# A change to a kernel

A Trainium2 kernel in raw Bass. Each change is traced through the code before it is run; then its result is given, and at the end why.

## The inputs

The reference program's inputs, by name, type and shape:

~~~text
x: float32 [32, 128, 256]
ctx_1024: float32 [32, 128, 256]
L0_xattn_igate_w: float32 [8, 768]
L0_xattn_igate_b: float32 [8]
L0_xattn_fgate_w: float32 [8, 768]
L0_xattn_fgate_b: float32 [8]
L0_xattn_out_w: float32 [256]
L0_ffn_gate_w: float32 [256, 8]
L0_ffn_w1: float32 [8, 256, 1024]
L0_ffn_b1: float32 [8, 1024]
L0_ffn_w2: float32 [8, 1024, 256]
L0_ffn_b2: float32 [8, 256]
~~~

## The kernel

This version passes the check below. Parts that the changes do not touch are left out, as marked.

~~~python
from contextlib import ExitStack
import concourse.bass as bass
from concourse import mybir
ALU = mybir.AluOpType
ACT = mybir.ActivationFunctionType
AX = mybir.AxisListType.X
F32 = mybir.dt.float32
F16 = mybir.dt.float16
BF16 = mybir.dt.bfloat16
I32 = mybir.dt.int32
P = 128
R = 2 * P
# ... lines 13 to 15 left out
W_SCALE = 64.0
class Chain:
    def __init__(self, sem, per_step):
        self.sem, self.per_step, self.base, self.n = sem, per_step, 0, 0
    def begin(self, step):
        self.base, self.n = step * self.per_step, 0
    def inc(self, ins):
        self.n += 1
        ins.then_inc(self.sem, 1)
    def wait(self, eng):
        eng.wait_ge(self.sem, self.base + self.n)
    def link(self, eng, ins):
        self.inc(ins)
        self.wait(eng)
    def end(self):
        assert self.n == self.per_step, (self.n, self.per_step)
def build(nc, x, ctx_in, igate_w, igate_b, fgate_w, fgate_b, out_w, gate_w, w1, b1, w2, b2, out):
    NB, S, D = x.shape
    NH = igate_b.shape[0]
    DH = D // NH
    HG = P // DH
    KC = D // P
    NE, _, F = w1.shape
    FC = F // P
    SB = 4
    NSTEP = NB // SB
    T = NB * S
# ... lines 43 to 45 left out
    NT = (2 * T + NE * (R - 1)) // R
    NL = NT + 2
# ... lines 48 to 52 left out
    HALVES = ((0, 0), (0, 1), (1, 0))
    DVE_NEXT, DVE_GATES, DVE_HERE, DVE_LAST, ACT_NEXT, ACT_HERE, ACT_LAST = 11, 2, 11, 31, 1, 1, 1
# ... lines 55 to 67 left out
    with ExitStack() as ctx:
        def sb(name, shape, dt=F32):
            return ctx.enter_context(nc.sbuf_tensor(name, shape, dt))
        def sem(name):
            return ctx.enter_context(nc.semaphore(name))
        w1s = sb("w1_halves", [P, NE, 2, KC, F], F16)
        w2s = sb("w2_halves", [P, NE, 2, FC, D], F16)
        xbuf = sb("x_slots", [P, 2, SB, D])
        xin = xbuf[:, 0, :, :]
        xres = xbuf[:, 1, :, :]
        ctxb = sb("ctx_slots", [P, SB, D])
        normed = sb("normed", [P, SB, D])
        vaug = sb("v_centred_and_one", [P, 2, SB, NH, DH + 1])
        qkT = sb("q_and_k_halves", [P, 2, SB, 2, 2 * KC, P], F16)
        E = sb("decay_slots", [P, SB, NH, P])
# ... lines 83 to 85 left out
        ident = sb("ident", [P, P])
# ... lines 87 to 91 left out
        gbias = sb("gate_bias_rows", [P, 2, NH])
        wraw = E[0:2 * NH, 0, :, :].rearrange("p a c -> p (a c)")[:, 0:3 * D]
# ... lines 94 to 101 stand in the diff
        tok = sb("token_ids", [P, SB])
        h_flat = sb("routing_work", [P, 5 * SB * NE])
        dl, key, oh1, oh2, dl2 = (
            h_flat[:, n * SB * NE:(n + 1) * SB * NE].rearrange("p (j e) -> p j e", j=SB) for n in range(5))
        rsum, tmp1, tmp2 = dl, key, dl2
        it_rev, it_base, it_tok = dl.bitcast(I32), key[:, 0, :].bitcast(I32), oh1[:, 0, 0:SB].bitcast(I32)
# ... lines 108 to 114 stand in the diff
        lnv = sb("ln_var", [P, SB])
        rs = sb("rstd", [P, SB])
# ... lines 117 to 122 left out
        lsg = sb("log_sigmoid", [P, SB, NH])
# ... lines 124 to 127 left out
        en = sb("exp_minus_max", [P, 2, SB, NH])
# ... lines 129 to 137 left out
        m2 = sb("top2", [P, SB])
        mask = sb("chosen", [P, SB, NE], BF16)
        p2 = sb("exp_top2", [P, SB])
# ... lines 141 to 144 left out
        fill = sb("expert_fill", [P, NE])
        ids_g = sb("ids_for_gather", [P, 4, R // P, 2], I32)
        ids_s = sb("ids_for_scatter", [P, 4, R // P, 2], I32)
        cntf, cnti, ntf, zer, endf = (v_flat[:, 7 * NL + n * NE:7 * NL + (n + 1) * NE] for n in range(5))
        cnti = cnti.bitcast(I32)
        cmpf = Hs[0:1, :, :, :].rearrange("p j h e -> p (j h e)")[:, 0:NL * NE].rearrange(
            "p (t e) -> p t e", e=NE)
        ps_s = ctx.enter_context(nc.psum_tensor("scores", [P, HG, 512], F32))
        ps_h = ctx.enter_context(nc.psum_tensor("pv", [P, 512], F32))
        ps_m = ctx.enter_context(nc.psum_tensor("gate_bank", [P, 512], F32))
        ps_x = ctx.enter_context(nc.psum_tensor("route_bank", [P, 512], F32))
# ... lines 156 to 161 left out
        ps_log = ps_x[:, 0:SB * NE].rearrange("p (j e) -> p j e", j=SB)
        ps_rank = ps_x[:, 64:64 + SB * NE]
# ... lines 164 to 169 stand in the diff
        s_tab = sem("table_written")
        s_wt = sem("gate_w_transposed")
        s_cd = sem("dve_consts")
        s_x = sem("x_in")
        s_xr = sem("x_residual_in")
        s_ctx = sem("ctx_in")
# ... lines 176 to 178 left out
        c_dn = Chain(sem("dve_next"), DVE_NEXT)
        c_dh = Chain(sem("dve_here"), DVE_HERE)
        c_an = Chain(sem("act_next"), ACT_NEXT)
        c_ah = Chain(sem("act_here"), ACT_HERE)
        c_dl = Chain(sem("dve_last"), DVE_LAST)
        c_al = Chain(sem("act_last"), ACT_LAST)
        c_ax = Chain(sem("act_log_f"), 1)
        c_dg = Chain(sem("dve_gates"), DVE_GATES)
# ... lines 187 to 189 left out
        s_vs = sem("v_summed")
# ... lines 191 to 213 left out
        s_s = sem("scores_ready")
        s_cm = sem("c_ready")
        s_pv = sem("pv_ready")
        s_hev = sem("h_in_sbuf")
# ... lines 218 to 221 left out
        s_x1 = sem("x1_ready")
        s_xf = sem("xf_ready")
# ... lines 224 to 230 stand in the diff
        s_mk = sem("chosen_ready")
        s_rk = sem("rank_ready")
# ... lines 233 to 235 left out
        def number(step):
            return step[0] * 2 + step[1]
        def run_steps(eng, prologue, body, epilogue):
            end = NSTEP // 2 - 1
            prologue((0, 0), (0, 1))
            body(None, (0, 0), (0, 1), (1, 0))
            with eng.Fori(0, end - 1) as i:
                body((i, 0), (i, 1), (i + 1, 0), (i + 1, 1))
                body((i, 1), (i + 1, 0), (i + 1, 1), (i + 2, 0))
            body((end - 1, 0), (end - 1, 1), (end, 0), (end, 1))
            body((end - 1, 1), (end, 0), (end, 1), None)
            body((end, 0), (end, 1), None, None)
            epilogue((end, 1))
# ... lines 249 to 262 stand in the diff
                sp.wait_ge(s_tab0, 2)
                sp.sem_inc(s_held, 1)
# ... lines 265 to 273 left out
                def write_scan(step):
                    g = number(step)
                    sp.wait_ge(s_run, g + 1)
                    sp.sem_inc(s_held, 1)
# ... lines 278 to 321 left out
                def body(last, step, nxt, after_next):
# ... lines 323 to 328 left out
                    if last is not None:
                        sp.wait_ge(s_lo, g * SB)
                        sp.sem_inc(s_held, 1)
                        weights(g * 2, 1)
                    sp.wait_ge(s_lo, g * SB + 1)
                    sp.sem_inc(s_held, 1)
# ... lines 335 to 339 left out
                    sp.sem_inc(s_held, 1)
# ... lines 341 to 343 left out
                    if nxt is not None:
                        read_scan(nxt, True, range(2, SB))
                        sp.wait_ge(s_lo, g * SB + 3)
                        sp.sem_inc(s_held, 1)
                        weights(g * 2 + 2, 0)
                    write_x1(step)
# ... lines 350 to 355 stand in the diff
            def _(pool):
                pool.sem_inc(s_rf, 1)
                pool.sem_inc(s_xfo, 16)
                tab0 = stage[:, 0, 0:2 * TB].rearrange("p (n w) -> p n w", w=2)
                pool.iota(tab0[:, :, 0:1].bitcast(I32), [[0, TB]], base=T, channel_multiplier=0).then_inc(s_tab0, 1)
                pool.memset(tab0[:, :, 1:2], 0.0).then_inc(s_tab0, 1)
                pool.memset(ident[:, :], 0.0).then_inc(s_c0, 1)
# ... lines 363 to 365 left out
                pool.affine_select(out=ident[:, :], in_=ident[:, :], compare_op=ALU.not_equal, fill=1.0,
                                   base=0, pattern=[[-1, P]], channel_multiplier=1).then_inc(s_cp, 1)
                pool.affine_select(out=tri[:, :], in_=tri[:, :], compare_op=ALU.is_ge, fill=0.0,
                                   base=0, pattern=[[1, P]], channel_multiplier=-1).then_inc(s_cp, 1)
                pool.affine_select(out=tri_s[:, :], in_=tri_s[:, :], compare_op=ALU.is_ge, fill=0.0,
                                   base=-1, pattern=[[1, P]], channel_multiplier=-1).then_inc(s_cp, 1)
# ... lines 372 to 380 left out
                def masks(step):
                    g = number(step)
                    for j in range(SB):
                        pool.wait_ge(s_e[j], (g + 1) * 16)
                        pool.sem_inc(s_held, 1)
                        pool.affine_select(out=E[:, j, :, :], in_=E[:, j, :, :], compare_op=ALU.is_ge, fill=big,
                                           base=0, pattern=[[0, NH], [1, P]], channel_multiplier=-1).then_inc(s_em, 1)
                def prologue(step, nxt):
                    masks(step)
                def x1_of(step):
# ... lines 391 to 397 left out
                    pool.sem_inc(s_held, 1)
                    pool.tensor_tensor(xres[:, :, :], xres[:, :, :], work[:, :, :], ALU.add).then_inc(s_x1, 1)
                def scatter(step):
                    g = number(step)
                    pool.wait_ge(s_rec, g + 1)
                    pool.sem_inc(s_held, 1)
                    for j in range(SB):
                        for k in range(2):
                            pool.indirect_dma_start(
                                table, bass.IndirectOffsetOnAxis(ap=sloti[:, j, k:k + 1], axis=0),
                                rec[:, j, k, :], None, bounds_check=TABLE - 1,
                                oob_is_err=False).then_inc(s_sc, 16)
                    pool.wait_ge(s_sc, (g + 1) * (2 * SB * 16))
                    pool.sem_inc(s_rf, 1)
                def body(last, step, nxt, after_next):
                    if nxt is not None:
                        masks(nxt)
# ... lines 415 to 424 stand in the diff
                    act.activation(y, ln, ACT.Exp, scale=-0.5).then_inc(done, 1)
                def next_guess(step):
                    c_an.begin(number(step))
                    rsqrt_guess(ve[:, :], lnv[:, :], rs[:, :], c_an, s_ve, s_rs, number(step) + 1)
# ... lines 429 to 432 left out
                def next_normed(step, first):
# ... lines 434 to 438 left out
                    act.wait_ge(s_ctx, (g + 1) * 16)
# ... lines 440 to 451 left out
                def log_sigmoid(step):
                    g = number(step)
                    act.wait_ge(s_na, g + 1)
                    c_ax.begin(g)
                    c_ax.link(act, act.activation(ex1[:, :, :], nabs[:, :, :], ACT.Exp))
                    act.activation(lsg[:, :, :], ex1[:, :, :], ACT.Ln, bias=1.0).then_inc(s_ln, 1)
                    c_ax.end()
                def exp_minus_max(step):
                    g = number(step)
                    act.wait_ge(s_mld, g + 1)
                    for j in range(SB):
                        ins = act.activation(
                            en[:, step[1], j, :].rearrange("p (u k) -> p k u", u=KC),
                            mld[:, j * NH:(j + 1) * NH].rearrange("p (k u) -> p k u", u=KC), ACT.Exp, scale=-1.0)
                    ins.then_inc(s_en, 1)
                def decay(step, j):
# ... lines 468 to 470 left out
                    for c in range(NH):
                        ins = act.activation(E[:, j, c, :], E[:, j, c, :], ACT.Exp, scale=-1.0,
# ... lines 473 to 483 left out
                def h_out(step, j, first=False):
                    g = number(step)
                    act.wait_ge(s_pv, g * SB + j + 1)
# ... lines 487 to 490 left out
                    act.activation(work[:, j, :].rearrange("p (h e) -> p h e", h=NH), h[:, :, 0:DH],
                                   ACT.Square).then_inc(s_hev, 1)
# ... lines 493 to 496 left out
                def x1_guess(step):
                    c_al.begin(number(step))
                    rsqrt_guess(ve[:, :], lnv[:, :], rs[:, :], c_al, s_ve2, s_rs2, number(step) + 1)
                    c_al.end()
                def xf_turned(step, r, last=False):
                    g = number(step)
                    vc = NSTEP if last else g + 3
# ... lines 504 to 527 stand in the diff
                    if nxt is not None:
                        log_sigmoid(nxt)
                    if last is not None:
# ... lines 531 to 567 left out
                def epilogue(step):
                    weights_high(step, 3)
                    x1_guess(step)
                    x1_normed(step, True)
                    xf_turned(step, 0, True)
                    xf_turned(step, 1)
                    second_gate(step)
                run_steps(act, prologue, body, epilogue)
# ... lines 576 to 587 stand in the diff
                    if not first:
                        pe.wait_ge(s_cm, (g - 1) * SB + 1)
                    for c in range(KC):
                        pe.transpose(ps_s[:, j, c * P:(c + 1) * P], normed[:, j, c * P:(c + 1) * P], ident[:, :])
                    for c in range(KC):
                        ins = pe.transpose(ps_s[:, j, (KC + c) * P:(KC + c + 1) * P],
                                           ctxb[:, j, c * P:(c + 1) * P], ident[:, :])
                    ins.then_inc(s_tq, 1)
                def gates(step, first):
# ... lines 597 to 599 left out
                    pe.wait_ge(s_cd, 1)
                    pe.wait_ge(s_ql, g * SB + SB)
                    for j in range(SB):
                        for c in range(2 * KC):
                            for n, (a, b) in enumerate(HALVES):
                                ins = pe.matmul(ps_m[:, j * 2 * NH:(j + 1) * 2 * NH], qkT[:, step[1], j, a, c, :],
# ... lines 606 to 622 left out
                def scores(step, j):
                    g = number(step)
                    pe.wait_ge(s_cm, g * SB + j + 1)
                    for u in range(KC):
                        for n, (a, b) in enumerate(HALVES):
                            for k in range(HG):
                                r = slice(DH * k, DH * k + DH)
                                ins = pe.matmul(ps_s[:, k, u * P:(u + 1) * P], qkT[r, step[1], j, a, KC + u, :],
                                                qkT[r, step[1], j, b, u, :], start=(n == 0), stop=(n == 2))
                    ins.then_inc(s_s, 1)
                def times_v(step, j):
                    g = number(step)
                    pe.wait_ge(s_cm, g * SB + j + 2)
                    pe.wait_ge(s_hev, g * SB + j + 1)
                    for u in range(KC):
                        for k in range(HG):
                            h = u * HG + k
                            ins = pe.matmul(ps_pv[j % 2][:, h * (DH + 1):(h + 1) * (DH + 1)], E[:, j, k * KC + u, :],
                                            vaug[:, step[1], j, h, :], start=True, stop=True)
                    ins.then_inc(s_pv, 1)
# ... lines 643 to 649 stand in the diff
                                               normed[:, 2 * r + j, c * P:(c + 1) * P], ident[:, :])
# ... lines 651 to 661 stand in the diff
                    pe.wait_ge(s_mk, g + 1)
                    chosen = mask[:, :, :].rearrange("p j e -> p (j e)")
                    pe.matmul(ps_rank, tri_s[:, :], chosen, start=True, stop=False)
                    for d in range(1, SB):
                        pe.matmul(ps_rank[:, d * NE:], ones[:, :], chosen[:, 0:(SB - d) * NE], start=False,
                                  stop=(d == SB - 1))
# ... lines 668 to 682 stand in the diff
                    scores(step, 0)
                    scores(step, 1)
# ... lines 685 to 707 left out
                def epilogue(step):
                    turn_xf(step, 0)
                    turn_xf(step, 1)
                    logits(step)
                    ranks(step)
                pe.sem_inc(s_lg, 1)
# ... lines 714 to 740 stand in the diff
                    c.link(dve, dve.scalar_tensor_tensor(out=y, in0=t, scalar=1.5, in1=y, op0=ALU.add, op1=ALU.mult))
                def stats(c, src, parts, mean_var, var_eps, ready):
                    for j in range(SB):
                        c.inc(dve.bn_stats(parts[:, j, :], src[:, j, :]))
                    c.wait(dve)
                    dve.sem_inc(s_held, 1)
                    for j in range(SB):
                        c.inc(dve.bn_aggr(mean_var[:, j, :], parts[:, j, :]))
                    c.wait(dve)
                    dve.tensor_scalar(var_eps[:, :], mean_var[:, :, 1], LN_EPS, None, ALU.add).then_inc(ready, 1)
# ... lines 751 to 754 left out
                def next_norm(step):
                    g = number(step)
                    dve.wait_ge(s_rs, g + 1)
                    refine(c_dn, ve[:, :], rs[:, :], nt1[:, :])
                    dve.scalar_tensor_tensor(out=nb[:, :], in0=mv[:, :, 0], scalar=-1.0, in1=rs[:, :],
                                             op0=ALU.mult, op1=ALU.mult).then_inc(s_nb, 1)
                    c_dn.end()
                def centre_v(step):
                    ctx_h = ctxb[:, :, :].rearrange("p j (h e) -> p (j h) e", h=NH)
                    vs = vsum[:, :, :].rearrange("p j h -> p (j h)")
                    dve.tensor_reduce(vs, ctx_h, AX, ALU.add).then_inc(s_vs, 1)
                    dve.wait_ge(s_vs, number(step) + 1)
                    v = vaug[:, step[1], :, :, :].rearrange("p j h e -> p (j h) e")[:, :, 0:DH]
                    dve.scalar_tensor_tensor(out=v, in0=vs.unsqueeze(2).broadcast_to([P, G, DH]), scalar=-1.0 / DH,
                                             in1=ctx_h, op0=ALU.mult, op1=ALU.add).then_inc(s_vc, 1)
                def q_low(step, j):
                    dve.wait_ge(s_te, number(step) * SB + j + 1)
                    hi, lo = (qkT[:, step[1], j, a, :, :].rearrange("p c t -> p (c t)") for a in range(2))
                    dve.tensor_tensor(lo, ps_s[:, j, :], hi, ALU.subtract).then_inc(s_ql, 1)
                def gate_bias(step):
                    g = number(step)
                    c_dg.begin(g)
                    f = gs[:, :, 1, :]
                    dve.wait_ge(s_gt, g + 1)
                    bias = gbias[:, :, :].rearrange("p a h -> p (a h)").unsqueeze(1).broadcast_to([P, SB, 2 * NH])
                    c_dg.link(dve, dve.scalar_tensor_tensor(
                        out=gs[:, :, :, :].rearrange("p j a h -> p j (a h)"),
                        in0=ps_gate.rearrange("p j a h -> p j (a h)"), scalar=1.0 / W_SCALE, in1=bias,
                        op0=ALU.mult, op1=ALU.add))
                    dve.scalar_tensor_tensor(out=nabs[:, :, :], in0=f, scalar=-1.0, in1=f, op0=ALU.mult,
                                             op1=ALU.min).then_inc(s_na, 1)
# ... lines 786 to 828 left out
                def h_norm(step):
# ... lines 830 to 845 left out
                    dve.tensor_scalar(hv[:, :], hv[:, :], LN_EPS, None, ALU.add).then_inc(s_hve, 1)
                def h_scaled(step):
# ... lines 848 to 853 left out
                    dve.tensor_tensor(sq, h, hy[:, :].unsqueeze(2).broadcast_to([P, G, DH]), ALU.mult).then_inc(s_ho, 1)
# ... lines 855 to 860 left out
                def x1_norm(step):
                    g, c = number(step), c_dl
                    dve.wait_ge(s_rs2, g + 1)
                    dve.scalar_tensor_tensor(out=nb[:, :], in0=mv[:, :, 0], scalar=-1.0, in1=rs[:, :],
# ... lines 865 to 870 stand in the diff
                    c.link(dve, dve.tensor_reduce(m1[:, :], ps_log, AX, ALU.max))
                    c.link(dve, dve.tensor_tensor(dl[:, :, :], ps_log, wide(m1[:, :]), ALU.subtract))
                    c.link(dve, dve.scalar_tensor_tensor(out=key[:, :, :], in0=dl[:, :, :], scalar=0.0,
                                                         in1=revidx[:, :, :], op0=ALU.is_equal, op1=ALU.mult))
# ... lines 875 to 878 left out
                    dve.tensor_reduce(m2[:, :], dl2[:, :, :], AX, ALU.max).then_inc(s_m2, 1)
# ... lines 880 to 884 left out
                    dve.tensor_tensor(mask[:, :, :], oh1[:, :, :], oh2[:, :, :], ALU.add).then_inc(s_mk, 1)
                def records(step):
# ... lines 887 to 896 left out
                    c.wait(dve)
# ... lines 898 to 904 left out
                    c.wait(dve)
                    for k, t in enumerate((tmp1, tmp2)):
                        c.inc(dve.tensor_reduce(slotf[:, :, k], t[:, :, :], AX, ALU.add))
                    c.wait(dve)
                    dve.tensor_copy(sloti[:, :, :], slotf[:, :, :]).then_inc(s_rec, 1)
                    c.end()
# ... lines 911 to 929 stand in the diff
                    c_of(step, 0)
                    if nxt is not None:
# ... lines 932 to 938 left out
                    if nxt is not None:
                        next_a(nxt)
# ... lines 941 to 950 stand in the diff
                    weights_low(step, 2)
                    c_of(step, 3)
# ... lines 953 to 963 left out
                        records(last)
                def epilogue(step):
# ... lines 966 to 976 stand in the diff
            E[:, 2:4, :, :].rearrange("p a c t -> p (a c t)").bitcast(F16),
            qkT[:, 1, :, :, :, :].rearrange("p j w c t -> p (j w c t)"))]
        xh = normed[:, :, :].rearrange("p (a b) d -> p a (b d)", a=2).bitcast(F16).rearrange(
            "p a (w c t) -> p a w c t", w=2, c=KC)
        yo = [x[:, 2 * b:2 * b + 2, :] for x in (ctxb, work) for b in range(2)]
# ... lines 982 to 994 stand in the diff
        s_xh = sem("row_halves")
        s_l1 = sem("layer1_quarter")
# ... lines 997 to 1013 left out
        def run_turns(eng, turn):
            turn(Turn(0, 0), True, NT)
            with eng.Fori(0, LOOP_TURNS) as i:
                for u in range(1, 5):
                    turn(Turn(i, u), False, NT)
            for t in range(4 * LOOP_TURNS + 1, NT + 1):
                turn(Turn(0, t), False, NT - t)
# ... lines 1021 to 1027 stand in the diff
                    if wait is not None:
                        wait()
                    sp.dma_start(dst[:, tr.slot(ahead), :, :],
                                 table[bass.ds(row, R), :].rearrange("(b p) w -> p b w", p=P))\
                      .then_inc(sems[tr.slot(ahead)], 16)
                def turn(tr, first, left):
                    if first:
                        for k in range(4):
                            ids(tr, k, ids_g, s_ig)
                        ids(tr, 0, ids_s, s_is)
                    if left > 4:
                        ids(tr, 4, ids_g, s_ig, lambda: sp.wait_ge(s_gx[tr.slot(0)], tr.landed(0, 2)))
                    if left > 1:
                        ids(tr, 1, ids_s, s_is, None if first else
                            lambda: sp.wait_ge(s_af, tr.t + (FREE0 - 2)))
                run_turns(sp, turn)
                for n in (NT, NT + 1):
                    sp.wait_ge(s_ig[n % 4], (n // 4 + 1) * 16)
# ... lines 1046 to 1054 stand in the diff
                    pool.sem_inc(s_held, 1)
                    for b in range(R // P):
                        pool.indirect_dma_start(xg[:, k, b, :], None, xf_dram,
                                                bass.IndirectOffsetOnAxis(ap=ids_g[:, k, b, 0:1], axis=0),
                                                bounds_check=T - 1, oob_is_err=False).then_inc(s_gx[k], 16)
                def add_rows(tr):
                    k = tr.slot(-1)
                    for b in range(R // P):
                        pool.wait_ge(s_y, tr.t * 2 + (Y0 - 1 + b))
                        pool.sem_inc(s_held, 1)
                        pool.indirect_dma_start(out_rows, bass.IndirectOffsetOnAxis(ap=ids_s[:, k, b, 0:1], axis=0),
                                                yo[k][:, b, :], None, bounds_check=T - 1, oob_is_err=False,
                                                compute_op=ALU.add).then_inc(s_add, 16)
                    pool.wait_ge(s_add, tr.t * (16 * 2))
                    pool.sem_inc(s_af, 1)
                def turn(tr, first, left):
                    if first:
                        for ahead in range(3):
                            gather(tr, ahead)
                    if left > 3:
                        if not first:
                            pool.wait_ge(s_xT, tr.t)
                        gather(tr, 3)
                    if not first:
                        add_rows(tr)
# ... lines 1080 to 1082 left out
            def _(pe):
                def turn_rows(tr, ahead):
                    pe.wait_ge(s_gx[tr.slot(ahead)], tr.landed(ahead, 2))
                    for c in range(KC):
                        for b in range(R // P):
                            ins = pe.transpose(ps_xt[:, c * R + b * P:c * R + b * P + P],
# ... lines 1089 to 1120 left out
                def turn(tr, first, left):
                    if first:
                        turn_rows(tr, 0)
                    else:
                        last = pe.value_load(exi[0:1, bass.ds(tr.t - 1, 1)], min_val=0, max_val=NE - 1)
                    if left > 0:
                        expert = pe.value_load(exi[0:1, bass.ds(tr.t, 1)], min_val=0, max_val=NE - 1)
                        pe.wait_ge(s_xh, tr.t + 1)
                        if left > 1:
                            turn_rows(tr, 1)
                        layer1(tr, expert, first)
                    if not first:
                        pe.wait_ge(s_y, tr.t * 2 + (Y0 - 4))
                        layer2(tr, last)
                run_turns(pe, turn)
            @block.scalar
            def _(act):
                act.wait_ge(s_tl, 2)
                def turn(tr, first, left):
                    if not left > 0:
                        return
                    expert = act.value_load(exi[0:1, bass.ds(tr.t, 1)], min_val=0, max_val=NE - 1)
                    for q in range(4):
                        if not first:
                            act.wait_ge(s_hh, tr.t * 4 + (q - 3))
                        act.wait_ge(s_l1, tr.t * 4 + (q + 1))
                        for n in range(FQ):
                            f = q * FQ + n
                            ins = act.activation(hf[:, f * R:(f + 1) * R], ps_s[:, q, n * R:(n + 1) * R],
                                                 ACT.Gelu, bias=b1T[:, bass.ds(expert, 1), f], scale=1.0 / W_SCALE)
                        ins.then_inc(s_ge, 1)
                run_turns(act, turn)
# ... lines 1153 to 1182 stand in the diff
                    dve.wait_ge(s_xT, tr.t + (ahead + 1))
                    src = ps_xt[:, :].rearrange("p (c t) -> p c t", c=KC)
                    hi, lo = (xh[:, tr.slot(ahead) % 2, w, :, :] for w in range(2))
                    dve.tensor_copy(hi, src).then_inc(s_xhi, 1)
                    dve.wait_ge(s_xhi, tr.t + (ahead + 1))
                    dve.tensor_tensor(lo, src, hi, ALU.subtract).then_inc(s_xh, 1)
                def split_gelu(tr, q):
                    dve.wait_ge(s_ge, tr.t * 4 + (q + 1))
                    src = hf[:, q * FQ * R:(q + 1) * FQ * R].rearrange("p (c t) -> p c t", c=FQ)
                    hi, lo = (hh[tr.slot(0) % 2][:, a, q * FQ:(q + 1) * FQ, :] for a in range(2))
                    dve.tensor_copy(hi, src).then_inc(s_hhi, 1)
                    dve.wait_ge(s_hhi, tr.t * 4 + (q + 1))
                    dve.tensor_tensor(lo, src, hi, ALU.subtract).then_inc(s_hh, 1)
# ... lines 1196 to 1208 left out
                def turn(tr, first, left):
                    if first:
                        split_rows(tr, 0)
                    else:
                        expert = dve.value_load(exi[0:1, bass.ds(tr.t - 1, 1)], min_val=0, max_val=NE - 1)
                    if left > 1:
                        if not first:
                            dve.wait_ge(s_l1, tr.t * 4)
                        split_rows(tr, 1)
                    if left > 0:
                        if not first:
                            dve.wait_ge(s_l2, tr.t + (L20 - 1))
                        for q in range(4):
                            split_gelu(tr, q)
                    if not first:
                        gate_rows(tr, expert)
# ... lines 1225 to 1242 left out
~~~

## The check

Each version is built for the chip and then run in the instruction-level simulator with its race detector on. The run must end, and the outputs must be finite and agree with the reference within bounds. A version can fail by a data race, a semaphore race, a deadlock, NaN or inf, wrong values, a read of memory that it has not written, or a refusal by the build. The simulator fills memory that was never written with NaN and refuses most reads of bytes that still belong to an earlier tile.

## Change 1, to the kernel above

~~~diff
--- before.py
+++ after.py
@@ -94,8 +94,9 @@
         wgr = E[:, 2, 0, 0:6 * KC * NH].rearrange("p (c o) -> p c o", c=3 * KC)
         graw = E[:, 3, 0, 0:2 * NH].rearrange("p (a h) -> p a h", a=2)
         b1raw = E[0:NE * FC, 1, 0, :]
+        gwr = E[:, 3, 1, 0:KC * NE].rearrange("p (k e) -> p k e", k=KC)
         wg = sb("gate_w_halves", [P, 2, 2 * KC, 2 * NH], F16)
-        gw = sb("router_w", [P, KC, NE])
+        gw = sb("router_w_halves", [P, 2, KC, NE], F16)
         b1T = sb("b1_turned", [P, NE, FC])
         revidx = sb("rev_index", [P, SB, NE])
         ebase = sb("expert_base", [P, NE])
@@ -108,7 +109,10 @@
         v_flat = vaug[0:1, :, :, :, :].rearrange("p a j h e -> p (a j h e)")
         exf, pastf, rowf, jf, it_j, rowi, exi = (v_flat[:, n * NL:(n + 1) * NL] for n in range(7))
         it_j, rowi, exi = (a.bitcast(I32) for a in (it_j, rowi, exi))
-        xT = ctxb[:, :, :].rearrange("p j (c t) -> p j c t", c=KC)
+        xT = ctxb[:, :, :].rearrange("p j d -> p (j d)").bitcast(F16).rearrange(
+            "p (w j c t) -> p w j c t", w=2, j=SB, c=KC)
+        b2r = qkT[:, 0, :, :, :, :].rearrange("p j w c t -> p (j w c t)").bitcast(F32).rearrange(
+            "p (e d) -> p e d", e=NE)
         st = sb("bn_parts", [P, SB, 6])
         mv = sb("mean_var", [P, SB, 2])
         ve = sb("var_eps", [P, SB])
@@ -164,6 +168,10 @@
         ps_tot = ps_x[:, 128:128 + NE]
         s_held = sem("held")
         s_const = sem("const_in")
+        s_b2 = sem("b2_in")
+        s_tl = sem("tiles_listed")
+        s_ij = sem("tile_numbers")
+        c_tl = Chain(sem("tile_list_steps"), 0)
         s_c0 = sem("zeroed")
         s_cp = sem("pool_consts")
         s_tab0 = sem("table_fill")
@@ -224,7 +232,8 @@
         s_xo = sem("x1_written")
         s_xfo = sem("xf_written")
         s_xt = sem("xf_turned")
-        s_xe = sem("xf_turned_in_sbuf")
+        s_xe = sem("xf_high")
+        s_xl = sem("xf_halves")
         s_lg = sem("logits_ready")
         s_m2 = sem("top2_ready")
         s_p2 = sem("exp_top2_ready")
@@ -249,14 +258,10 @@
         with nc.Block() as block:
             @block.sync
             def _(sp):
-                for o, gate in ((0, igate_w), (NH, fgate_w)):
-                    for r in range(HG):
-                        sp.dma_start(wraw[o + KC * r:o + KC * r + KC, :], gate[r::HG, :]).then_inc(s_const, 16)
-                sp.dma_start(b1raw, b1.rearrange("e (c p) -> (e c) p", p=P)).then_inc(s_const, 16)
                 sp.dma_start(xin[:, :, :], xs_dram[0]).then_inc(s_x, 16)
                 sp.dma_start(ctxb[:, :, :], ctx_dram[0]).then_inc(s_ctx, 16)
                 sp.dma_start(xres[:, :, :], xs_dram[0]).then_inc(s_xr, 16)
-                sp.dma_start(gw[:, :, :], gate_w.rearrange("(k p) e -> p k e", p=P)).then_inc(s_const, 16)
+                sp.dma_start(gwr, gate_w.rearrange("(k p) e -> p k e", p=P)).then_inc(s_const, 16)
                 sp.dma_start(outw[:, :], out_w.partition_broadcast(P)).then_inc(s_const, 16)
                 for a, gate in ((0, igate_b), (1, fgate_b)):
                     sp.dma_start(graw[:, a, :], gate.partition_broadcast(P)).then_inc(s_const, 16)
@@ -350,6 +355,8 @@
                     if after_next is not None and not (isinstance(g, int) and g + 3 == NSTEP):
                         load_x((after_next[0] + after_next[1], 1 - after_next[1]))
                 run_steps(sp, prologue, body, write_xf)
+                sp.wait_ge(s_s, (NSTEP - 1) * SB)
+                sp.dma_start(b2r, b2.partition_broadcast(P)).then_inc(s_b2, 16)
                 sp.wait_ge(s_xo, 16 * NSTEP)
                 sp.wait_ge(s_xfo, 16 * (NSTEP + 1))
             @block.gpsimd
@@ -415,10 +422,18 @@
                     x1_of(step)
                     if last is not None:
                         scatter(last)
-                run_steps(pool, prologue, body, scatter)
+                def epilogue(step):
+                    pool.wait_ge(s_pv, NSTEP * SB)
+                    pool.iota(it_j, [[1, NL]], base=0, channel_multiplier=0).then_inc(s_ij, 1)
+                    scatter(step)
+                run_steps(pool, prologue, body, epilogue)
             @block.scalar
             def _(act):
                 act.preload_act_table_set("natural_log_exp_and_others")
+                for o, gate in ((0, igate_w), (NH, fgate_w)):
+                    for r in range(HG):
+                        act.dma_start(wraw[o + KC * r:o + KC * r + KC, :], gate[r::HG, :]).then_inc(s_const, 16)
+                act.dma_start(b1raw, b1.rearrange("e (c p) -> (e c) p", p=P)).then_inc(s_const, 16)
                 def rsqrt_guess(var, ln, y, chain, ready, done, count):
                     act.wait_ge(ready, count)
                     chain.link(act, act.activation(ln, var, ACT.Ln))
@@ -504,24 +519,24 @@
                     act.wait_ge(s_xt, g * (SB // 2) + r + 1)
                     if r == 0:
                         act.wait_ge(s_vc, vc)
-                    act.activation(xT[:, 2 * r:2 * r + 2, :, :].rearrange("p j c t -> p (j c t)"), ps_x[:, :],
+                    act.activation(xT[:, 0, 2 * r:2 * r + 2, :, :].rearrange("p j c t -> p (j c t)"), ps_x[:, :],
                                    ACT.Copy).then_inc(s_xe, 1)
                 def second_gate(step):
                     act.wait_ge(s_m2, number(step) + 1)
-                    act.activation(p2[:, :], m2[:, :], ACT.Exp).then_inc(s_p2, 1)
+                    act.activation(p2[:, :], m2[:, :], ACT.Exp, scale=1.0 / W_SCALE).then_inc(s_p2, 1)
                 def prologue(step, nxt):
                     next_guess(step)
+                    c_an.end()
                     next_normed(step, True)
                     for j in range(SB):
                         turned(step, j)
+                    log_sigmoid(step)
+                    next_guess(nxt)
                     c_an.end()
-                    next_guess(nxt)
                     next_normed(nxt, True)
+                    exp_minus_max(step)
                     for j in range(SB):
                         turned(nxt, j)
-                    c_an.end()
-                    log_sigmoid(step)
-                    exp_minus_max(step)
                     for j in range(SB - 1):
                         decay(step, j)
                 def body(last, step, nxt, after_next):
@@ -576,12 +591,6 @@
             @block.tensor
             def _(pe):
                 pe.wait_ge(s_cp, 10)
-                pe.wait_ge(s_const, 16 * (2 * HG + 5))
-                for c in range(3 * KC):
-                    ins = pe.transpose(ps_x[:, 16 * c:16 * c + 16], wraw[:, c * P:(c + 1) * P],
-                                       ident[0:2 * NH, 0:2 * NH])
-                ins = pe.transpose(ps_x[:, 256:256 + NE * FC], b1raw, ident[0:NE * FC, 0:NE * FC])
-                ins.then_inc(s_wt, 1)
                 def turn(step, j, first):
                     g = number(step)
                     pe.wait_ge(s_qn, g * SB + j + 1)
@@ -643,7 +652,7 @@
                 def turn_xf(step, r):
                     g = number(step)
                     pe.wait_ge(s_xf, g * SB + 2 * r + 2)
-                    pe.wait_ge(s_xe, g * (SB // 2) + r + 1)
+                    pe.wait_ge(s_xl, g * (SB // 2) + r + 1)
                     for j in range(2):
                         for c in range(KC):
                             ins = pe.transpose(ps_x[:, (j * KC + c) * P:(j * KC + c + 1) * P],
@@ -651,11 +660,12 @@
                     ins.then_inc(s_xt, 1)
                 def logits(step):
                     g = number(step)
-                    pe.wait_ge(s_xe, g * (SB // 2) + SB // 2 + 1)
+                    pe.wait_ge(s_xl, g * (SB // 2) + SB // 2 + 1)
                     for j in range(SB):
                         for c in range(KC):
-                            ins = pe.matmul(ps_log[:, j, :], xT[:, j, c, :], gw[:, c, :],
-                                            start=(c == 0), stop=(c == KC - 1))
+                            for n, (a, b) in enumerate(HALVES):
+                                ins = pe.matmul(ps_log[:, j, :], xT[:, a, j, c, :], gw[:, b, c, :],
+                                                start=(c == 0 and n == 0), stop=(c == KC - 1 and n == 2))
                     ins.then_inc(s_lg, 1)
                 def ranks(step):
                     g = number(step)
@@ -668,15 +678,23 @@
                     for j in range(SB):
                         ins = pe.matmul(ps_tot, ones[:, :], mask[:, j, :], start=(j == 0), stop=(j == SB - 1))
                     ins.then_inc(s_rk, 1)
+                def turn_weights():
+                    pe.wait_ge(s_const, 16 * (2 * HG + 5))
+                    for c in range(3 * KC):
+                        ins = pe.transpose(ps_x[:, 16 * c:16 * c + 16], wraw[:, c * P:(c + 1) * P],
+                                           ident[0:2 * NH, 0:2 * NH])
+                    ins = pe.transpose(ps_x[:, 256:256 + NE * FC], b1raw, ident[0:NE * FC, 0:NE * FC])
+                    ins.then_inc(s_wt, 1)
                 def prologue(step, nxt):
                     for j in range(SB):
                         turn(step, j, True)
+                    turn_weights()
                     gates(step, True)
-                    for j in range(SB):
-                        turn(nxt, j, True)
                     log_f_sum(step)
                     turn_a(step)
                     turn_max(step)
+                    for j in range(SB):
+                        turn(nxt, j, True)
                 def body(last, step, nxt, after_next):
                     if nxt is not None:
                         gates(nxt, False)
@@ -714,27 +732,9 @@
                 run_steps(pe, prologue, body, epilogue)
             @block.vector
             def _(dve):
-                for s, n in ((s_cm, 1), (s_hev, 1), (s_xe, 1)):
+                for s, n in ((s_cm, 1), (s_hev, 1), (s_xl, 1)):
                     dve.sem_inc(s, n)
                 dve.wait_ge(s_cp, 10)
-                dve.wait_ge(s_wt, 1)
-                c_cd = Chain(sem("dve_setup"), 0)
-                c_cd.inc(dve.tensor_copy(wgr[:, :, :], ps_x[:, 0:16 * 3 * KC].rearrange("p (c o) -> p c o", c=3 * KC)))
-                for a in range(2):
-                    c_cd.inc(dve.tensor_copy(gbias[:, a, :].rearrange("p (k u) -> p k u", u=KC),
-                                             graw[:, a, :].rearrange("p (u k) -> p k u", u=KC)))
-                c_cd.inc(dve.tensor_copy(b1T[:, :, :], ps_x[:, 256:256 + NE * FC].rearrange("p (e c) -> p e c", e=NE)))
-                c_cd.inc(dve.tensor_copy(revidx[:, :, :], it_rev[:, :, :]))
-                c_cd.inc(dve.tensor_copy(ebase[:, :], it_base[:, :]))
-                c_cd.inc(dve.tensor_copy(fill[:, :], it_base[:, :]))
-                c_cd.inc(dve.tensor_copy(tok[:, :], it_tok[:, :]))
-                c_cd.wait(dve)
-                c_cd.link(dve, dve.tensor_tensor(wgr[:, KC:2 * KC, :], wgr[:, KC:2 * KC, :],
-                                                 wgr[:, 2 * KC:3 * KC, :], ALU.add))
-                c_cd.link(dve, dve.tensor_scalar(wg[:, 0, :, :], wgr[:, 0:2 * KC, :], W_SCALE, None, ALU.mult))
-                c_cd.link(dve, dve.scalar_tensor_tensor(out=wg[:, 1, :, :], in0=wgr[:, 0:2 * KC, :], scalar=W_SCALE,
-                                                        in1=wg[:, 0, :, :], op0=ALU.mult, op1=ALU.subtract))
-                dve.sem_inc(s_cd, 1)
                 def refine(c, var, y, t):
                     c.link(dve, dve.tensor_tensor(t, y, y, ALU.mult))
                     c.link(dve, dve.scalar_tensor_tensor(out=t, in0=t, scalar=-0.5, in1=var, op0=ALU.mult, op1=ALU.mult))
@@ -865,6 +865,10 @@
                                              op0=ALU.mult, op1=ALU.mult).then_inc(s_xb, 1)
                 def wide(ap):
                     return ap.unsqueeze(2).broadcast_to([P, SB, NE])
+                def xf_low(step, r):
+                    dve.wait_ge(s_xe, number(step) * (SB // 2) + r + 1)
+                    hi, lo = (xT[:, a, 2 * r:2 * r + 2, :, :].rearrange("p j c t -> p (j c t)") for a in range(2))
+                    dve.tensor_tensor(lo, ps_x[:, :], hi, ALU.subtract).then_inc(s_xl, 1)
                 def choose(step):
                     g, c = number(step), c_dl
                     dve.wait_ge(s_lg, g + 2)
@@ -911,19 +915,42 @@
                 def turned_low(step):
                     for j in range(SB):
                         q_low(step, j)
+                def constants():
+                    dve.wait_ge(s_wt, 1)
+                    c_cd = Chain(sem("dve_setup"), 0)
+                    c_cd.inc(dve.tensor_copy(wgr[:, :, :], ps_x[:, 0:16 * 3 * KC].rearrange("p (c o) -> p c o", c=3 * KC)))
+                    for a in range(2):
+                        c_cd.inc(dve.tensor_copy(gbias[:, a, :].rearrange("p (k u) -> p k u", u=KC),
+                                                 graw[:, a, :].rearrange("p (u k) -> p k u", u=KC)))
+                    c_cd.inc(dve.tensor_copy(b1T[:, :, :], ps_x[:, 256:256 + NE * FC].rearrange("p (e c) -> p e c", e=NE)))
+                    c_cd.inc(dve.tensor_copy(revidx[:, :, :], it_rev[:, :, :]))
+                    c_cd.inc(dve.tensor_copy(ebase[:, :], it_base[:, :]))
+                    c_cd.inc(dve.tensor_copy(fill[:, :], it_base[:, :]))
+                    c_cd.inc(dve.tensor_copy(tok[:, :], it_tok[:, :]))
+                    c_cd.wait(dve)
+                    c_cd.link(dve, dve.tensor_tensor(wgr[:, KC:2 * KC, :], wgr[:, KC:2 * KC, :],
+                                                     wgr[:, 2 * KC:3 * KC, :], ALU.add))
+                    c_cd.link(dve, dve.tensor_scalar(wg[:, 0, :, :], wgr[:, 0:2 * KC, :], W_SCALE, None, ALU.mult))
+                    c_cd.link(dve, dve.scalar_tensor_tensor(out=wg[:, 1, :, :], in0=wgr[:, 0:2 * KC, :], scalar=W_SCALE,
+                                                            in1=wg[:, 0, :, :], op0=ALU.mult, op1=ALU.subtract))
+                    c_cd.link(dve, dve.tensor_scalar(gw[:, 0, :, :], gwr, W_SCALE, None, ALU.mult))
+                    c_cd.link(dve, dve.scalar_tensor_tensor(out=gw[:, 1, :, :], in0=gwr, scalar=W_SCALE,
+                                                            in1=gw[:, 0, :, :], op0=ALU.mult, op1=ALU.subtract))
+                    dve.sem_inc(s_cd, 1)
                 def prologue(step, nxt):
                     next_stats(step)
                     next_norm(step)
+                    centre_v(step)
                     turned_low(step)
-                    centre_v(step)
+                    constants()
+                    gate_bias(step)
                     next_stats(nxt)
-                    next_norm(nxt)
-                    gate_bias(step)
-                    turned_low(nxt)
                     log_f(step)
                     next_a(step)
+                    next_norm(nxt)
                     running_max(step, True)
                     max_log_decay(step)
+                    turned_low(nxt)
                 def body(last, step, nxt, after_next):
                     if nxt is not None:
                         gate_bias(nxt)
@@ -941,10 +968,14 @@
                         centre_v(nxt)
                     if nxt is not None:
                         running_max(nxt, False)
+                    if last is not None:
+                        xf_low(last, 0)
                     c_of(step, 2)
                     if nxt is not None:
                         max_log_decay(nxt)
                     weights_low(step, 1)
+                    if last is not None:
+                        xf_low(last, 1)
                     if after_next is not None:
                         next_stats(after_next)
                         next_norm(after_next)
@@ -966,11 +997,35 @@
                     weights_low(step, 3)
                     x1_stats(step)
                     x1_norm(step)
+                    xf_low(step, 0)
+                    xf_low(step, 1)
                     choose(step)
                     records(step)
                 run_steps(dve, prologue, body, epilogue)
-        b2r = qkT[:, 0, :, :, :, :].rearrange("p j w c t -> p (j w c t)").bitcast(F32).rearrange(
-            "p (e d) -> p e d", e=NE)
+                one, c, NJ = slice(0, 1), c_tl, NL
+                dve.wait_ge(s_ij, 1)
+                c.inc(dve.tensor_copy(jf, it_j))
+                c.inc(dve.memset(zer[:, :], 0.0))
+                c.link(dve, dve.tensor_tensor(cntf[:, :], fill[one, :], ebase[one, :], ALU.subtract))
+                c.link(dve, dve.tensor_scalar(cnti[:, :], cntf[:, :], float(R - 1), None, ALU.add))
+                c.link(dve, dve.tensor_scalar(cnti[:, :], cnti[:, :], R.bit_length() - 1, None,
+                                              ALU.logical_shift_right))
+                c.link(dve, dve.tensor_copy(ntf[:, :], cnti[:, :]))
+                c.link(dve, dve.tensor_tensor_scan(endf[:, :], ntf[:, :], zer[:, :], 0.0, ALU.add, ALU.add))
+                jw = jf[:, :].unsqueeze(2).broadcast_to([1, NJ, NE])
+                ew = endf[:, :].unsqueeze(1).broadcast_to([1, NJ, NE])
+                nw = ntf[:, :].unsqueeze(1).broadcast_to([1, NJ, NE])
+                c.link(dve, dve.tensor_tensor(cmpf[:, :, :], jw, ew, ALU.is_ge))
+                c.link(dve, dve.tensor_reduce(exf[:, :], cmpf[:, :, :], AX, ALU.add))
+                c.link(dve, dve.tensor_tensor(cmpf[:, :, :], cmpf[:, :, :], nw, ALU.mult))
+                c.link(dve, dve.tensor_reduce(pastf[:, :], cmpf[:, :, :], AX, ALU.add))
+                c.link(dve, dve.tensor_tensor(rowf[:, :], jf[:, :], pastf[:, :], ALU.subtract))
+                c.link(dve, dve.tensor_scalar(pastf[:, :], exf[:, :], float(NE), float(R), ALU.is_lt, ALU.mult))
+                c.link(dve, dve.tensor_tensor(rowf[:, :], rowf[:, :], pastf[:, :], ALU.mult))
+                c.link(dve, dve.scalar_tensor_tensor(out=rowf[:, :], in0=exf[:, :], scalar=float(T), in1=rowf[:, :],
+                                                     op0=ALU.mult, op1=ALU.add))
+                dve.tensor_copy(rowi[:, :], rowf[:, :]).then_inc(s_tl, 1)
+                dve.tensor_scalar(exi[:, :], exf[:, :], float(NE - 1), None, ALU.min).then_inc(s_tl, 1)
         xg = xbuf[:, :, :, :].rearrange("p a (q b) d -> p (a q) b d", q=2)
         hf = E[:, 0:2, :, :].rearrange("p a c t -> p (a c t)")
         hh = [x.rearrange("p (w c t) -> p w c t", w=2, c=FC) for x in (
@@ -982,13 +1037,8 @@
         ps_xt = ps_t
         ps_y = (ps_h, ps_m)
         FQ = FC // 4
-        s_b2 = sem("b2_in")
-        s_tl = sem("tiles_listed")
-        s_ij = sem("tile_numbers")
-        c_tl = Chain(sem("tile_list_steps"), 0)
         s_ig = [sem(f"gather_ids_in{k}") for k in range(4)]
         s_is = [sem(f"scatter_ids_in{k}") for k in range(4)]
-        s_xg0 = sem("rows_cleared")
         s_gx = [sem(f"rows_in{k}") for k in range(4)]
         s_xT = sem("rows_turned")
         s_xhi = sem("rows_high")
@@ -1021,7 +1071,6 @@
         with nc.Block() as block:
             @block.sync
             def _(sp):
-                sp.dma_start(b2r, b2.partition_broadcast(P)).then_inc(s_b2, 16)
                 sp.wait_ge(s_tl, 2)
                 def ids(tr, ahead, dst, sems, wait=None):
                     row = sp.value_load(rowi[0:1, bass.ds(tr.t + ahead, 1)], min_val=0, max_val=PAD_ROW)
@@ -1046,9 +1095,6 @@
             @block.gpsimd
             def _(pool):
                 pool.sem_inc(s_af, FREE0)
-                pool.iota(it_j, [[1, NL]], base=0, channel_multiplier=0).then_inc(s_ij, 1)
-                pool.memset(xbuf[:, :, :, :], 0.0).then_inc(s_xg0, 1)
-                pool.wait_ge(s_xg0, 1)
                 def gather(tr, ahead):
                     k = tr.slot(ahead)
                     pool.wait_ge(s_ig[k], tr.landed(ahead))
@@ -1153,30 +1199,6 @@
             @block.vector
             def _(dve):
                 dve.sem_inc(s_y, Y0)
-                one, c, NJ = slice(0, 1), c_tl, NL
-                dve.wait_ge(s_ij, 1)
-                c.inc(dve.tensor_copy(jf, it_j))
-                c.inc(dve.memset(zer[:, :], 0.0))
-                c.link(dve, dve.tensor_tensor(cntf[:, :], fill[one, :], ebase[one, :], ALU.subtract))
-                c.link(dve, dve.tensor_scalar(cnti[:, :], cntf[:, :], float(R - 1), None, ALU.add))
-                c.link(dve, dve.tensor_scalar(cnti[:, :], cnti[:, :], R.bit_length() - 1, None,
-                                              ALU.logical_shift_right))
-                c.link(dve, dve.tensor_copy(ntf[:, :], cnti[:, :]))
-                c.link(dve, dve.tensor_tensor_scan(endf[:, :], ntf[:, :], zer[:, :], 0.0, ALU.add, ALU.add))
-                jw = jf[:, :].unsqueeze(2).broadcast_to([1, NJ, NE])
-                ew = endf[:, :].unsqueeze(1).broadcast_to([1, NJ, NE])
-                nw = ntf[:, :].unsqueeze(1).broadcast_to([1, NJ, NE])
-                c.link(dve, dve.tensor_tensor(cmpf[:, :, :], jw, ew, ALU.is_ge))
-                c.link(dve, dve.tensor_reduce(exf[:, :], cmpf[:, :, :], AX, ALU.add))
-                c.link(dve, dve.tensor_tensor(cmpf[:, :, :], cmpf[:, :, :], nw, ALU.mult))
-                c.link(dve, dve.tensor_reduce(pastf[:, :], cmpf[:, :, :], AX, ALU.add))
-                c.link(dve, dve.tensor_tensor(rowf[:, :], jf[:, :], pastf[:, :], ALU.subtract))
-                c.link(dve, dve.tensor_scalar(pastf[:, :], exf[:, :], float(NE), float(R), ALU.is_lt, ALU.mult))
-                c.link(dve, dve.tensor_tensor(rowf[:, :], rowf[:, :], pastf[:, :], ALU.mult))
-                c.link(dve, dve.scalar_tensor_tensor(out=rowf[:, :], in0=exf[:, :], scalar=float(T), in1=rowf[:, :],
-                                                     op0=ALU.mult, op1=ALU.add))
-                dve.tensor_copy(rowi[:, :], rowf[:, :]).then_inc(s_tl, 1)
-                dve.tensor_scalar(exi[:, :], exf[:, :], float(NE - 1), None, ALU.min).then_inc(s_tl, 1)
                 dve.wait_ge(s_tl, 2)
                 dve.wait_ge(s_b2, 16)
                 def split_rows(tr, ahead):
~~~

### Trace

1. Hunks in order.
- Views: `gwr` in E slot 3 row 1; `gw` becomes fp16 halves; `xT` becomes fp16 halves over `ctxb`; `b2r` over qkT slot 0 is named earlier.
- Semaphores: `s_b2`, `s_tl`, `s_ij`, `c_tl` are declared earlier; `s_xl` is new; `s_xg0` goes.
- SP: `wraw` and `b1raw` loads move to the ACT queue; `gw` load becomes `gwr`; `b2r` load moves to the end of block 1.
- Pool: the iota of `it_j` moves to an epilogue; the `xbuf` memset is removed.
- ACT: `xT[:, 0]`, `second_gate` scale 1/64, prologue reordered.
- PE: `turn_weights` after `turn(step)`; `turn(nxt)` last; logits with three half products; waits on `s_xl`.
- DVE: setup becomes `constants()`; `xf_low` added; prologue reordered, `centre_v(step)` ahead of `turned_low(step)`; tile list moved into block 1.

2. Constant count. `s_const` receives 2*HG increments of 16 from `wraw`, then one each for `b1raw`, `gwr`, `outw`, and two for `graw`: 16*(2*HG+5). PE waits for exactly that full total, so the split over two queues does not matter. DVE waits `s_wt` behind it, so `gwr` has landed before `tensor_scalar(gw[:, 0...], gwr, ...)`. Row 1 of slot 3 is disjoint from `graw` in row 0 and from `wgr` in slot 2. The next visible use of E follows `write_scan`, which waits `s_run`; `running_max` stands after `constants()`. Closed as far as printed.

3. PSUM in the PE prologue. `turn(nxt, j, True)` has no wait for `ps_s` to be free. Could it overwrite step 0's turned data under `q_low`? `gates(step, True)` comes earlier on PE and has `pe.wait_ge(s_ql, g * SB + SB)`, i.e. 4, so all four `q_low(0, j)` are complete. Each waits `s_te`, behind ACT's read. Closed. `turn_weights` writes `ps_x`; `gates` then waits `s_cd` 1, behind DVE's reads of it.

4. Prologue deadlock. ACT: guess(0), normed(0), turned(0), log_sigmoid(0), guess(1). DVE: stats(0), norm(0), centre_v(0), q_low(0), constants, gate_bias(0), stats(1), log_f(0), next_a(0), norm(1). log_sigmoid(0) needs `s_na` 1 from gate_bias(0), which needs PE gates(0), which needs `s_cd` and `s_ql` 4; all precede it. guess(1) needs `s_ve` 2 from stats(1), issued before log_f. norm(1) needs `s_rs` 2, whose ACT producer follows only log_sigmoid(0). PE turn(1) follows turn_max(0), and ACT turned(1) follows exp_minus_max(0). No cycle shows.

5. Shared statistics. stats(1) rewrites `ve` after DVE saw `s_rs` 1, hence after ACT's Ln read. norm(1) rewrites `nb` after `s_rs` 2; ACT's queue is strict FIFO, and normed(0) stands before guess(1). The chain count of `c_dn` is 4+4 in stats plus 3 in refine = 11, equal to DVE_NEXT, although other work now sits between begin and end. `c_an.end()` sees one link after each guess. Closed.

6. `centre_v(step)` in the DVE prologue. It reads `ctxb` at once: `dve.tensor_reduce(vs, ctx_h, AX, ALU.add)`, with `ctx_h = ctxb[...]`. Who orders this behind `sp.dma_start(ctxb[:, :, :], ctx_dram[0]).then_inc(s_ctx, 16)`? There is no wait in front of the reduce; its only wait, on `s_vs`, is after it.
Before the change `turned_low(0)` came first: `q_low` waits `s_te`, ACT's turn waits for `s_tq`, PE's transpose reads `ctxb` after `s_qn`, and ACT's `next_normed` has `act.wait_ge(s_ctx, (g + 1) * 16)`. The order came through that path.
Now DVE has only passed `s_cp` 10 (pool constants), next_stats(0) and `s_rs` 1. `s_rs` comes from `rsqrt_guess`, which waits only `s_ve` and its own chain; ACT's `s_ctx` wait is in `next_normed`, after the guess. So `s_rs` 1 carries nothing about ctx.

7. Can the queue order close it? `xin` is issued before `ctxb` on SP, and the statistics read x. The landing of x precedes nothing of ctx: the Trainium skill's DMA page says that only a DMA's full completion increment shows its data landed, and that transfers on one queue are not ordered in completion. Even a completed x leaves the ctx write free.
The body of `next_stats` (lines 751 to 754) is left out; a wait on `s_ctx` there would close this. Its visible input is x, and those four lines must hold the def, the chain begin and the stats call. Nothing printed orders the read; the race stands on the printed lines. In the loop body `centre_v(nxt)` comes after `gate_bias(nxt)`, whose `s_gt` wait reaches ctx through PE; only the prologue call is exposed.

8. `xf_low` counts. `s_xl` starts at 1. Step 0: `turn_xf(0,0)` waits 1; ACT writes the high half and raises `s_xe` to 1; `xf_low(0,0)` waits `s_xe` 1 and raises `s_xl` to 2; `turn_xf(0,1)` waits 2; logits waits 3. Step g: 2g+1, 2g+2, 2g+3; at the last step 2*NSTEP+1 is reached by the epilogue's calls. `s_xe` now starts at 0, fitting `g*2+r+1`. The low half reads `ps_x` before PE may rewrite it. Bytes of `xT`: 2*SB*D fp16 = SB*D fp32, exactly `ctxb`. Placement in the ACT and PE bodies is in left-out lines and stays undecided.

9. Logits. Both operands are fp16; start only at c=0, n=0 and stop at the last. Logits are 64 times larger; ordering is unchanged and `scale=1.0 / W_SCALE` restores the second gate. Closed for the printed arithmetic.

10. Moves out of block 2. `b2r` waits `s_s` (NSTEP-1)*SB: scores of step NSTEP-2, the last even step and last reader of qkT slot 0, are complete. The final step uses slot 1. The iota into `vaug` waits `s_pv` NSTEP*SB, so every `times_v` has read `vaug`; DVE waits `s_ij` before its own writes there. `fill` is read after the records chain's later waits.

11. Removed memset of `xbuf`. Padding ids leave gathered rows unwritten, but `xin` and `xres` covered both halves with finite values in block 1, so no NaN enters, and the block boundary separates the uses. Closed.

12. Weighing. The expected first failure is the unordered DVE read of `ctxb` in prologue `centre_v(step)` against the first ctx DMA. It is met near the very start, before any value check. Schedules where ctx lands early give right values, but the detector still finds no order. The remaining doubt is a possible wait in the omitted `next_stats`, and the unseen bodies around `xf_low`. Forecast: a data race.

Verdict before the run: it fails with a data race (chance of passing: 24 in 100).

### Result

The version failed with a data race.

~~~text
RaceCondition: Single-core race (core 0)
READ(ctx_slots) without proper synchronization with prior op WRITE(ctx_slots) that updates ctx_in to 16, but this READ only waited on ctx_in >= 0. The prior op is SDMA packets on HWDGE queue of SP (qSPDynamicHW) engines 0,1,2,3,4,5,6,7,8,9,10,11,12,13,14,15 (#1 on engine 0).
Prior Instruction I-53 :  SP DMACopy out=[dt.float32@ctx_slots_set:[[1024, 128], [256, 4], [1, 256]]] in=[dt.float32@in_ctx_1024_set:[[256, 128], [32768, 4], [1, 256]]] queue=qSPDynamicHW mode=Copy oob_is_err=True cce_op=AluOpType.bypass single_packet=False ant_dge_precooked=True  update:S[ctx_in]+=16
Current Instruction I-3405 : DVE TensorReduce out=[dt.float32@v_sum_set:[[32, 128], [1, 32]]] in=[dt.float32@ctx_slots_set:[[1024, 128], [32, 32], [1, 32]]] op=AluOpType.add axis=AxisListType.X  update:S[v_summed]++1
~~~

## Trying a fix

Step 6 found this fault: I-3405 is the `centre_v(step)` reduce, with `ctx_in >= 0` known, and I-53 is SP's first ctx load, raising it to 16. The repair must supply that count before the read; the prologue suffices, since the body call follows `gate_bias(nxt)`.

~~~diff
--- before.py
+++ after.py
@@ -941,4 +941,5 @@
                     next_stats(step)
                     next_norm(step)
+                    dve.wait_ge(s_ctx, 16)
                     centre_v(step)
                     turned_low(step)
~~~

The wait for 16 takes the first load's full increment before the reduce, and that load needs nothing from DVE, so no deadlock arises. The next ctx load likely waits for `s_vc`, which follows this wait, so its increment is ordered. `centre_v` keeps its early place. The remaining risk is a second fault that the early stop hid, in the moved tile list, the reordered prologue or the unseen placement around `xf_low`. Chance of passing: 77 in 100.

The patched version passed the check.

The run confirms that the one added wait clears the race and that nothing the early stop had hid fails the check; the patched version was not run on a chip. The patch cures the fault and gives up nothing: `turned_low(step)`, next on DVE, needs ctx through `s_te` anyway. The forecast's `s_vc` wait before the next ctx load was a guess at left-out lines.

## Why change 1 failed

The deciding rule is in the Trainium skill's DMA page: only the full completion increment shows that the data landed. Before the change `turned_low(step)` ran first, and `q_low`'s wait on `s_te` stood behind the transposes of `ctxb`, which brought that increment with it. Without it a chip can sum stale bytes, wholly or in part. Whether the first load would usually win by timing was not tried.

The trace in hindsight. The forecast was right. Step 6 decided it, by setting the reduce against the waits DVE had passed; step 7 rejected queue order as a substitute. Step 7's open doubt, a wait on `s_ctx` inside the left-out body of `next_stats`, is settled by the message: DVE had waited for no count of it. Recounted: 4 + 4 + 3 = 11 in step 5, and 2*NSTEP + 1 for `s_xl` in step 8, both hold. Steps 2, 4 and 8 leaned in part on left-out bodies. The patched version, one wait apart, passed, so the `xf_low` placement, the moved tile list and the dropped memset got past the simulator; that settles nothing about the chip.

To carry over. When calls in a prologue are reordered, list for each moved reader of a DMA's destination the waits its engine has passed by then. If the completion used to arrive only through the call it has overtaken, the reader needs another wait in front of it that carries that completion: for example on the DMA's own semaphore, or on work that stands, directly or through other engines, behind a wait for that count.
